# A change to a kernel

A Trainium2 kernel in raw Bass for eight cores. Each change is traced through the code before it is run; then its result is given, and at the end why.

## The inputs

From the reference program:

~~~python
kernel_name = 'mk_conv_attn_hybrid_d2_conv_nhwc256_r4_cf2033'
~~~

The reference program's inputs, by name, type and shape, before any split over the cores:

~~~text
x: float32 [8, 56, 56, 64]
L0_conv_W: float32 [64, 64]
L1_attn_g_ffn1: float32 [64]
L1_attn_b_ffn1: float32 [64]
L1_attn_g_mhsa: float32 [64]
L1_attn_b_mhsa: float32 [64]
L1_attn_g_conv: float32 [64]
L1_attn_b_conv: float32 [64]
L1_attn_g_ffn2: float32 [64]
L1_attn_b_ffn2: float32 [64]
L1_attn_g_out: float32 [64]
L1_attn_b_out: float32 [64]
L1_attn_f1_ng: float32 [64]
L1_attn_f1_nb: float32 [64]
L1_attn_f1_w1: float32 [256, 64]
L1_attn_f1_b1: float32 [256]
L1_attn_f1_w2: float32 [64, 256]
L1_attn_f1_b2: float32 [64]
L1_attn_f2_ng: float32 [64]
L1_attn_f2_nb: float32 [64]
L1_attn_f2_w1: float32 [256, 64]
L1_attn_f2_b1: float32 [256]
L1_attn_f2_w2: float32 [64, 256]
L1_attn_f2_b2: float32 [64]
L1_attn_a_ng: float32 [64]
L1_attn_a_nb: float32 [64]
L1_attn_qkv_w: float32 [192, 64]
L1_attn_qkv_b: float32 [192]
L1_attn_rel_w: float32 [4, 16]
L1_attn_out_w: float32 [64, 64]
L1_attn_out_b: float32 [64]
L1_attn_c_ng: float32 [64]
L1_attn_c_nb: float32 [64]
L1_attn_pw1_w: float32 [128, 64]
L1_attn_pw1_b: float32 [128]
L1_attn_dw_w: float32 [64, 31]
L1_attn_dw_b: float32 [64]
L1_attn_bn_g: float32 [64]
L1_attn_bn_b: float32 [64]
L1_attn_pw2_w: float32 [64, 64]
L1_attn_pw2_b: float32 [64]
L1_ffn_gate_w: float32 [64, 16]
L1_ffn_gate_b: float32 [16]
L1_ffn_w1: float32 [16, 64, 128]
L1_ffn_w2: float32 [16, 64, 128]
L1_ffn_w3: float32 [16, 128, 64]
~~~

## The kernel

This version passes the check below. Parts that the changes do not touch are left out, as marked.

~~~python
from contextlib import ExitStack
import math
import numpy as np
import concourse.bass as bass
from concourse import mybir
from concourse.alu_op_type import AluOpType as ALU
ACT = mybir.ActivationFunctionType
AX = mybir.AxisListType
F32 = mybir.dt.float32
F16 = mybir.dt.float16
U32 = mybir.dt.uint32
ds = bass.ds
NCORES, SIDE, C = 8, 56, 64
T = SIDE * SIDE
HALF = T // 2
NCH = 4
CH = HALF // NCH
# ... lines 18 to 22 left out
HEADS, HD = 4, 16
# ... lines 24 to 29 left out
ATILE, HTILE = 128, 64
QT = AW // ATILE
assert AT0[NAC] == T and AWIDTHS[0] % HTILE == 0 and all(w % ATILE == 0 for w in AWIDTHS[1:])
FK = 2
FB = 2 * FK
TAPS = 31
PAD = TAPS // 2
EXPERTS, HID = 16, 128
TRIG0, NTRIG = C, 32
ONE_ROW = TRIG0 + 24
FEAT = TRIG0 + NTRIG
# ... lines 41 to 57 left out
EPS = 1e-5
LN_T, LN_F1, LN_MHSA, LN_A, LN_CONV, LN_C, LN_FFN2, LN_F2, LN_OUT, LN_T2 = range(10)
def build(nc, x, tables, trig, iota, sel, params, dw, w_conv, w_f1u, w_f1d, w_f2u, w_f2d,
          wqk, wv, wo, w_pw1, w_pw2, w_gate, b_gate, w_e1, w_e2, w_e3, out):
    with ExitStack() as ctx:
# ... lines 63 to 73 left out
        f1u, f1d = sb("f1u", [128, FB, 128]), sb("f1d", [128, FK, C])
        f2u, f2d = sb("f2u", [128, FB, 128]), sb("f2d", [128, FK, C])
# ... lines 76 to 78 left out
        CS = {n: cscaled[:, i, :] for i, n in enumerate(("ffn1", "mhsa", "conv", "ffn2"))}
        shift = sb("shift", [C, FEAT])
# ... lines 81 to 83 left out
        e3 = sb("e3", [128, EXPERTS, C])
        sel16 = sb("sel16", [128, EXPERTS // 2, 128], F16)
        xt = sb("xt", [TOK, NHT, 128])
        X = sb("X", [128, HALF])
        U = sb("U", [128, HALF])
        G = sb("G", [128, HALF])
        Z = sb("Z", [128, HALF])
        Z2 = sb("Z2", [128, HALF])
        XHL = sb("XHL", [128, 2, T], F16)
        OS = XHL[:, :, :].rearrange("p a t -> p (a t)").bitcast(F32)
        QB = sb("QB", [128, HEADS, T], F16)
# ... lines 95 to 100 stand in the diff
        hall = sb("hall", [128, T])
        hS, QP = hall[0:FEAT, :], hall[:, :].bitcast(F16).rearrange("p (e t) -> p e t", e=2)
# ... lines 103 to 114 left out
        FA = prf[:, 0:2 * FB * CH].rearrange("p (a f n) -> p a f n", a=2, f=FB)
# ... lines 116 to 120 left out
        CI, CX = [prf[:, k * (HALF + 2 * PAD):(k + 1) * (HALF + 2 * PAD)] for k in range(2)]
        SWAPS = [slice(CH * c + 2 * PAD if c else 0, CH * (c + 1) + 2 * PAD) for c in range(NCH)]
# ... lines 123 to 130 left out
        QM = prf[:, 2 * FB * CH:2 * FB * CH + HEADS * AWIDTHS[0] // 2].bitcast(F16).rearrange("p (h n) -> p h n", h=HEADS)
# ... lines 132 to 140 left out
        ps = ctx.enter_context(nc.psum_tensor("ps", [128, 8, 512], F32))
# ... lines 142 to 144 left out
        def isem(name):
            return sem(name)
        x_turned, x_copied = isem("x_turned"), isem("x_copied")
        gn_stat, gn_step, gn_mean, gn_var, gn_sd, gn_done = [
            isem(n) for n in ("gn_stat", "gn_step", "gn_mean", "gn_var", "gn_sd", "gn_done")]
        gsq_ready, nrm_ready, nclip_ready, nsd_ready, ninv_ready, xn_ready = [
            isem(n) for n in ("gsq_ready", "nrm_ready", "nclip_ready", "nsd_ready", "ninv_ready", "xn_ready")]
        dup_ready, hi_ready, lo_ready = isem("dup_ready"), isem("hi_ready"), isem("lo_ready")
        t_ready, t_copied = isem("t_ready"), isem("t_copied")
        sim_ready, relu_ready, simsq_ready, y_part, y_added = [
            isem(n) for n in ("sim_ready", "relu_ready", "simsq_ready", "y_part", "y_added")]
        cen_ready, csq_ready, var_ready, sd_ready, rstd_ready, norm_ready = [
            isem(n) for n in ("cen_ready", "csq_ready", "var_ready", "sd_ready", "rstd_ready", "norm_ready")]
        log_kept, cen_kept, scale_kept, u_scaled = isem("log_kept"), isem("cen_kept"), isem("scale_kept"), isem("u_scaled")
        up_ready, silu_ready, down_ready, u_ready = isem("up_ready"), isem("silu_ready"), isem("down_ready"), isem("u_ready")
        feat_ready, qk_ready, qk_hi, qk_copied, low_ready, v_ready, v_copied, v_zeroed = [
            isem(n) for n in ("feat_ready", "qk_ready", "qk_hi", "qk_copied", "low_ready", "v_ready", "v_copied", "v_zeroed")]
        qm_zeroed, qm_ready, lone_set, qp_ready = isem("qm_zeroed"), isem("qm_ready"), isem("lone_set"), isem("qp_ready")
        high_landed, low_landed = isem("high_landed"), isem("low_landed")
        st_ready, exp_ready, o_part, o_copied = [isem(n) for n in ("st_ready", "exp_ready", "o_part", "o_copied")]
        max_ready, mstep, mrow_ready, mq_ready = [isem(n) for n in ("max_ready", "mstep", "mrow_ready", "mq_ready")]
        max_read = [isem("max_read_even"), isem("max_read_odd")]
        den_ready, lden_ready, rden_ready, on_ready, proj_ready = [
            isem(n) for n in ("den_ready", "lden_ready", "rden_ready", "on_ready", "proj_ready")]
        glu_ready, sig_ready, ci_ready, halo_ready, tap_done, swap_ready, half_added, pec_ready, conv_ready, act_ready, pw2_ready = [
            isem(n) for n in ("glu_ready", "sig_ready", "ci_ready", "halo_ready", "tap_done", "swap_ready", "half_added", "pec_ready", "conv_ready", "act_ready", "pw2_ready")]
        gate_ready, tanh_ready = isem("gate_ready"), isem("tanh_ready")
        route_step = [isem("route_step_first"), isem("route_step_rest")]
        tok_ready, tok_copied = isem("tok_ready"), isem("tok_copied")
        h_ready, gsilu_ready, hid_ready, eo_ready, scaled_ready, sum_done, fin_ready, fin_added = [
            isem(n) for n in ("h_ready", "gsilu_ready", "hid_ready", "eo_ready", "scaled_ready", "sum_done", "fin_ready", "fin_added")]
        dp_zeroed, dp_turned, dp_copied, spread_ready, spread_copied = [
            isem(n) for n in ("dp_zeroed", "dp_turned", "dp_copied", "spread_ready", "spread_copied")]
        shift_added, out_added = isem("shift_added"), isem("out_added")
# ... lines 179 to 185 left out
        def tb(name):
            return tab[:, TAB[name], :]
        def pc(name, n=128):
            return par[0:n, PCOL[name]:PCOL[name] + 1]
        def hcol(c):
            return slice(c * CH, (c + 1) * CH)
        def act_power(act, n, ready, logs, powers, src, dst, bias, power, count, scale=1.0):
            for c in range(count + 1):
                if c < count:
                    ready(c)
                    act.activation(SD[:, hcol(c % NCH)], src(c), ACT.Ln, bias=bias, scale=scale).then_inc(logs, 1)
# ... lines 197 to 204 left out
        with nc.Block() as block:
# ... lines 206 to 235 left out
            def _(pe):
                def supports(first, end):
                    for i, (j, p, m, h, lo) in enumerate(pieces[:end]):
                        if i >= first:
                            mm = pe.matmul(ps[p:p + m, j // TB, C * (j % TB):C * (j % TB) + C], G[:, lo:lo + m],
# ... lines 241 to 250 left out
                pe.matmul(ps[:, 4, 0:1], tb("gnmix"), gn[:, 0:1], start=True, stop=True).then_inc(gn_mean, 1)
                pe.wait_ge(gn_step, 4)
                pe.matmul(ps[:, 5, 0:1], tb("gnmix"), gn[:, 4:5], start=True, stop=True).then_inc(gn_var, 1)
# ... lines 254 to 256 left out
                for c in range(NCH):
                    pe.wait_ge(gsq_ready, c + 1)
                    pe.matmul(ps[:, 4 + c, 0:CH], tb("sum"), SQ[:, hcol(c)], start=True, stop=True).then_inc(nrm_ready, 1)
                supports(*SUPPORTS_AT[1])
                for u in range(2 * NCH):
                    c, h = u // 2, u % 2
# ... lines 263 to 271 stand in the diff
                for dst, src in first_loads:
                    act.dma_start(dst, src).then_inc(first_loaded, 16)
                act.preload_act_table_set(LN_EXP)
                for k in range(NB):
                    cols, n = bank_cols(k)
                    act.wait_ge(x_turned, k + 1)
                    act.activation(X[:, cols], ps[:, k, 0:n], ACT.Copy).then_inc(x_copied, 1)
                act.wait_ge(gn_var, 1)
                act.wait_ge(eps_made, 2)
                act.activation(gn[:, 5:6], ps[:, 5, 0:1], ACT.Ln, bias=pc("eps5")).then_inc(gn_sd, 1)
                act.wait_ge(gn_sd, 1)
                act.activation(gn[:, 6:7], gn[:, 5:6], ACT.Exp, scale=-0.5).then_inc(gn_sd, 1)
                for c in range(NCH):
                    act.wait_ge(gn_done, c + 1)
                    act.activation(SQ[:, hcol(c)], G[:, hcol(c)], ACT.Square).then_inc(gsq_ready, 1)
                act_power(act, 0, lambda c: act.wait_ge(nclip_ready, c + 1), nsd_ready, ninv_ready,
                          lambda c: SQ[:, hcol(c)], RS, 0.0, -0.5, NCH)
                for u in range(2 * NCH):
                    c, h = u // 2, u % 2
                    act.wait_ge(dup_ready, u + 1)
                    act.activation(XHL[:, 0, HALF * h + CH * c:HALF * h + CH * (c + 1)], ps[:, 4 + u % 4, 0:CH], ACT.Copy).then_inc(hi_ready, 1)
# ... lines 293 to 302 left out
            def _(dve):
                dve.memset(pc("eps5"), EPS).then_inc(eps_made, 1)
                dve.memset(pc("eps_sq"), EPS * EPS).then_inc(eps_made, 1)
# ... lines 306 to 333 left out
        with nc.Block() as block:
# ... lines 335 to 399 left out
            def _(pool):
                done = [0]
                def step(ins):
# ... lines 403 to 410 left out
                    step(pool.tensor_scalar(w, tb("center"), pc(f"g_{n}"), None, ALU.mult))
# ... lines 412 to 453 left out
            def _(dve):
                for n in range(NSIM):
# ... lines 456 to 458 left out
                    dve_square(dve, n)
# ... lines 460 to 512 stand in the diff
                        for h in range(2):
                            mm = pe.matmul(ps[64 * h:64 * h + 64, ffn_bank(c - 1) + DOWN_BANK, 0:CH], down[:, k, :], FA[:, (c - 1) % 2, FK * h + k, :],
                                           start=(k == 0), stop=(k == FK - 1))
                    mm.then_inc(down_ready, 1)
        def act_ffn(act, f, bias):
# ... lines 518 to 532 stand in the diff
            return slice(AT0[m], AT0[m] + AWIDTHS[m])
        def full_tiles(m):
# ... lines 535 to 549 left out
        def pe_max_step(pe, m, p):
            g = steps_before(m) + p
            kc, n = divmod(p, steps_per_kc(m))
            keys, bank = slice(QC * kc, QC * (kc + 1)), 3 + 2 * (g % 2)
# ... lines 554 to 556 left out
            def operands(h, queries):
# ... lines 558 to 568 left out
            else:
                for h in range(HEADS):
                    half = slice(HTILE * (h % 2), HTILE * (h % 2 + 1))
# ... lines 572 to 591 left out
        def pe_max_rows(pe, m, bank):
            pe.wait_ge(mstep, m * 4 + 4)
            for h in range(HEADS):
# ... lines 595 to 598 left out
                if half_tile(m):
                    half = slice(HTILE * (h % 2), HTILE * (h % 2 + 1))
# ... lines 601 to 603 left out
        def act_max_rows(act, m, bank):
            act.wait_ge(mrow_ready, m + 1)
            for h in range(HEADS):
                act.activation(QB[MROW:MROW + 2, h, chunk(m)], ps[32 * h:32 * h + 2, bank, 0:AWIDTHS[m]], ACT.Copy).then_inc(mq_ready, 1)
        with nc.Block() as block:
# ... lines 609 to 611 left out
            assert QKBANK[0] != VBANK[(VGROUPS - 1) % 2]
            PER_KC = steps_per_kc(0)
            assert AWIDTHS[0] <= QC
            @block.tensor
            def _(pe):
                def project(i):
                    pe.wait_ge(norm_ready, NCH * LN_A + min((QC * (i + 1) - 1) // CH + 1, NCH))
                    for part in range(2):
# ... lines 620 to 622 left out
                        pe.matmul(ps[:, QKBANK[part], 0:QC], wqk_sb[:, part, :], hS[:, QC * i:QC * (i + 1)],
                                  start=True, stop=True).then_inc(qk_ready, 1)
                def project_values(g):
                    if g >= 2:
                        pe.wait_ge(v_copied, g - 1)
# ... lines 628 to 638 stand in the diff
                pe.wait_ge(qm_ready, HEADS)
                for kc in range(NQC):
                    pe.wait_ge(qk_hi, 2 * (kc + 1))
                    for n in range(PER_KC):
# ... lines 643 to 645 left out
                        for g, step in enumerate(VALUES_AFTER):
                            if step == PER_KC * kc + n:
# ... lines 648 to 651 left out
            def _(act):
                def copy_values(k):
                    act.wait_ge(v_ready, k + 1)
                    n = min(4, KT - 4 * k)
# ... lines 656 to 672 stand in the diff
                        bank = ps[:, QKBANK[part], 0:QC]
                        act.wait_ge(qk_ready, u + 1)
# ... lines 675 to 678 left out
                for k in range(VGROUPS):
                    copy_values(k)
# ... lines 681 to 702 stand in the diff
                dve.wait_ge(qm_zeroed, 1)
                for h in range(HEADS):
                    rows = slice(SCORE_ROWS * h, SCORE_ROWS * (h + 1))
# ... lines 706 to 709 left out
            def scatter(queue, dst, k, src, landed):
                for h in range(HEADS):
                    queue.dma_start(dst[SCORE_ROWS * k:SCORE_ROWS * (k + 1), h, :],
                                    src[SCORE_ROWS * h:SCORE_ROWS * (h + 1), :]).then_inc(landed, 16)
            @block.gpsimd
            def _(pool):
                pool.memset(QM[:, :, :], 0.0).then_inc(qm_zeroed, 1)
                pool.memset(V[0:KDUP, KT - 1, :], 0.0).then_inc(v_zeroed, 1)
                for u in range(2 * NQC):
                    cols = slice(QC * (u // 2), QC * (u // 2 + 1))
# ... lines 720 to 723 left out
                for dst, k, src in ((KB, 1, LO4[1]), (QB, 2, LO4[0])):
# ... lines 725 to 847 left out
        with nc.Block() as block:
# ... lines 849 to 911 left out
            def pe_experts(pe, i, first):
                for e in range(EXPERTS):
                    pe.wait_ge(hid_ready, i * EXPERTS + e + 1)
                    s = hidden_slot(i, e)
                    if first and e == 2:
                        pe.wait_ge(lo_ready, 4 * NCH - 2)
# ... lines 918 to 924 left out
                    if e == 2 and first:
                        pe.wait_ge(lo_ready, 4 * NCH)
# ... lines 927 to 944 left out
                act.wait_ge(scaled_ready, i * PAIRS + (q + 1))
                act.activation(DB[:, q % 2, :], ps[:, 7, 0:QC], ACT.Copy).then_inc(spread_copied, 1)
# ... lines 947 to 955 stand in the diff
                        mm = pe.matmul(ps[0:TOK, GATE_BANK[group], EXPERTS * n:EXPERTS * (n + 1)], XHL[:, part, TOK * n:TOK * (n + 1)], gate16[:, :],
                                       start=(part == 0), stop=(part == 1))
# ... lines 958 to 974 left out
            def dve_scale(dve, i, q):
# ... lines 976 to 981 left out
                dve.tensor_tensor(TM[:, q % 2, :] if q else OF, DB[:, q % 2, :], ps[:, 6, 0:QC], ALU.mult).then_inc(scaled_ready, 1)
            def dve_finish(dve, i):
                dve.wait_ge(fin_ready, i + 2)
                o = OUT[:, ds(i * TC, TC), :]
                dve.tensor_tensor(o, ps[0:TOK, 7, 0:TC * C].rearrange("p (t c) -> p t c", c=C), o, ALU.add).then_inc(fin_added, 1)
            def dve_experts(dve, i, first, route=None):
                for e in range(EXPERTS):
                    dve.wait_ge(gsilu_ready, i * EXPERTS + (e + 1))
                    dve.wait_ge(eo_ready, i * PAIRS + (e // 2 + 1))
                    dve.tensor_tensor(HB[:, e % NH, :], SL[:, e % NH, :], ps[:, 2 * hidden_slot(i, e) + 1, 0:QC], ALU.mult).then_inc(hid_ready, 1)
# ... lines 992 to 998 left out
            def pool_sums(pool, i):
                for q in range(1, PAIRS - (i == NQC - 1)):
                    pool.wait_ge(sum_done, i * (PAIRS - 1) + (q + 1))
                    pool.wait_ge(scaled_ready, i * PAIRS + (q + 3))
                    pool.tensor_tensor(OF, OF, TM[:, q % 2, :], ALU.add).then_inc(sum_done, 1)
            @block.tensor
            def _(pe):
                def pe_pw2(c):
                    pe.wait_ge(act_ready, c + 1)
                    pe.matmul(ps[:, c, 0:CH], pw2_sb[:, :], Z[:, hcol(c)], start=True, stop=True).then_inc(pw2_ready, 1)
                def project(u):
                    c, h = u // 2, u % 2
                    pe.wait_ge(on_ready, u + 1)
                    pe.matmul(ps[64 * h:64 * h + 64, 4 + c, 0:CH], wo_sb[:, :], Z[:, hcol(u % 4)], start=True, stop=True).then_inc(proj_ready, 1)
                for u in range(2 * NCH):
# ... lines 1014 to 1016 left out
                    pe.matmul(ps[:, u % 4, 0:CH], tb("headsum"), OS[:, HALF * h + CH * c:HALF * h + CH * (c + 1)], start=True, stop=True).then_inc(den_ready, 1)
                    if u >= 3 and u % 2:
                        project(u - 3)
# ... lines 1020 to 1027 stand in the diff
                        mm = pe.matmul(ps[:, 4 * k + c, 0:CH], pw1_sb[:, k, :], Z2[:, hcol(c)], start=True, stop=True)
                    mm.then_inc(glu_ready, 1)
                pe.wait_ge(halo_ready, 4)
                pe.wait_ge(ci_ready, NCH)
                for c in range(NCH):
# ... lines 1033 to 1035 left out
                    for k in range(0, PE_TAPS, 2):
                        for row in range(2):
                            rows = slice(C * row, C * (row + 1))
                            for swapped in range(2):
                                out_half = 1 - row if swapped else row
                                tap, src = k + swapped, CX if swapped else CI
                                mm = pe.matmul(ps[C * out_half:C * (out_half + 1), 4 + 2 * (c % 2) + row, 0:CH], dwdiag[rows, tap, :],
                                               src[rows, CH * c + tap:CH * (c + 1) + tap], start=(k == 0), stop=(k == PE_TAPS - 2))
                    mm.then_inc(pec_ready, 1)
                    if c == 2:
                        pe_pw2(0)
# ... lines 1047 to 1066 stand in the diff
                    pe_experts(pe, i, False)
                pe_spread(pe, NQC - 1, PAIRS - 1)
# ... lines 1069 to 1071 left out
            def _(act):
                act.preload_act_table_set(LN_EXP)
                def inverse(u):
                    act.wait_ge(den_ready, u + 1)
# ... lines 1076 to 1083 stand in the diff
                act.wait_ge(halo_ready, 4)
                act.wait_ge(ci_ready, NCH)
                for cols in SWAPS:
                    for row in range(2):
                        act.activation(CX[C * row:C * (row + 1), cols], CI[C * (1 - row):C * (2 - row), cols], ACT.Copy).then_inc(swap_ready, 1)
                for c in range(NCH):
# ... lines 1090 to 1101 stand in the diff
                act.preload_act_table(ACT.Silu)
                act_tanh(act, 0)
# ... lines 1104 to 1108 left out
            def _(dve):
                def route(group, stage):
# ... lines 1111 to 1115 left out
                    if stage == "logits":
                        dve.wait_ge(gate_ready, group + 1)
                        dve.tensor_tensor(LG[:, g, :], ps[0:TOK, GATE_BANK[group], EXPERTS * g.start:EXPERTS * g.stop].rearrange("p (n e) -> p n e", e=EXPERTS),
                                          wide(gateb[0:TOK, :].unsqueeze(1)), ALU.add).then_inc(done, 1)
                    elif stage in ("max0", "max1"):
# ... lines 1121 to 1134 left out
                    elif stage == "weights":
                        dve.wait_ge(tanh_ready, group + 1)
                        for k, half in enumerate((0.5, -0.5)):
                            dve.tensor_scalar(gw[:, 2 + k, g], gw[:, 1, g], half, 0.5, ALU.mult, ALU.add).then_inc(done, 1)
                        dve.wait_ge(done, 7)
                        for k, dst in enumerate((DP, OH)):
                            dve.tensor_tensor(dst[:, g, :], wide(iota_sb[0:TOK, :].unsqueeze(1)), wide(topf[:, g, k:k + 1]), ALU.is_equal).then_inc(done, 1)
                    elif stage == "products":
                        for k, dst in enumerate((DP, OH)):
                            dve.wait_ge(done, 8 + k)
                            dve.tensor_tensor(dst[:, g, :], dst[:, g, :], wide(gw[:, 2 + k, g].unsqueeze(2)), ALU.mult).then_inc(done, 1)
                    else:
                        dve.wait_ge(done, 11)
                        dve.tensor_tensor(DP[:, g, :], DP[:, g, :], OH[:, g, :], ALU.add).then_inc(done, 1)
# ... lines 1149 to 1153 left out
                def add_projection(c):
                    dve.wait_ge(proj_ready, 2 * c + 2)
                    dve.scalar_tensor_tensor(U[:, hcol(c)], ps[:, 4 + c, 0:CH], pc("out_b"), U[:, hcol(c)], ALU.add, ALU.add).then_inc(u_ready, 1)
                for u in range(2 * NCH):
# ... lines 1158 to 1161 left out
                    dve.tensor_tensor(Z[:, hcol(u % 4)], OS[:, HALF * h + CH * c:HALF * h + CH * (c + 1)], SQ[:, hcol(u % 4)], ALU.mult).then_inc(on_ready, 1)
                    if u >= 5 and u % 2:
# ... lines 1164 to 1171 stand in the diff
                    dve.wait_ge(sig_ready, c + 1)
                    dve.scalar_tensor_tensor(CI[:, PAD + CH * c:PAD + CH * (c + 1)], ps[:, c, 0:CH], pc("pw1_ba"), SQ[:, hcol(c)], ALU.add, ALU.mult).then_inc(ci_ready, 1)
                dve.wait_ge(ci_ready, NCH)
                dve.tensor_copy(CI[0:64, PAD + HALF:], CI[64:128, PAD:2 * PAD]).then_inc(halo_ready, 1)
                dve.tensor_copy(CI[64:128, 0:PAD], CI[0:64, HALF:HALF + PAD]).then_inc(halo_ready, 1)
# ... lines 1177 to 1181 left out
                def tap(pair, n):
                    k = PE_TAPS + n
                    for c in (2 * pair, 2 * pair + 1):
                        cols = slice(CH * c + k, CH * (c + 1) + k)
                        if n == 0:
                            dve.tensor_scalar(G[:, hcol(c)], CI[:, cols], dw_sb[:, k:k + 1], None, ALU.mult).then_inc(tap_done, 1)
                        else:
                            dve.wait_ge(tap_done, taps_done(pair, n - 1) - (c % 2 == 0))
                            dve.scalar_tensor_tensor(G[:, hcol(c)], CI[:, cols], dw_sb[:, k:k + 1], G[:, hcol(c)], ALU.mult, ALU.add).then_inc(tap_done, 1)
                def add_tensor_taps(c):
                    dve.wait_ge(pec_ready, c + 1)
                    dve.wait_ge(tap_done, taps_done(c // 2, DVE_TAPS - 1))
                    dve.tensor_tensor(G[:, hcol(c)], ps[:, 4 + 2 * (c % 2), 0:CH], G[:, hcol(c)], ALU.add).then_inc(half_added, 1)
                    dve.wait_ge(half_added, c + 1)
                    dve.tensor_tensor(G[:, hcol(c)], ps[:, 5 + 2 * (c % 2), 0:CH], G[:, hcol(c)], ALU.add).then_inc(conv_ready, 1)
                def add_pw2(c):
                    dve.wait_ge(pw2_ready, c + 1)
                    dve.scalar_tensor_tensor(U[:, hcol(c)], ps[:, c, 0:CH], pc("pw2_b"), U[:, hcol(c)], ALU.add, ALU.add).then_inc(u_ready, 1)
# ... lines 1200 to 1207 left out
                add_pw2(0)
                add_pw2(1)
# ... lines 1210 to 1224 stand in the diff
                    dve.tensor_tensor(XHL[:, 1, cols], ps[:, 4 + u % 4, 0:CH], XHL[:, 0, cols], ALU.subtract).then_inc(lo_ready, 1)
                    for stage in ROUTE_AFTER_DUP.get(u, ()):
# ... lines 1227 to 1231 left out
                dve_finish(dve, NQC - 1)
            @block.gpsimd
# ... lines 1234 to 1240 stand in the diff
                    pool_sums(pool, i)
            @block.sync
            def _(sp):
                for i in range(NQC):
                    sp.wait_ge(fin_added, i + 2)
                    tiles = slice(TC * i, TC * (i + 1))
# ... lines 1247 to 1252 left out
def _tables():
    p = np.arange(128)
    half, ch = p // C, p % C
    same_half = half[:, None] == half[None, :]
    t = np.zeros((128, len(TABLES), 128), np.float32)
    t[:, TAB["ident"]] = np.eye(128)
    t[:, TAB["center"]] = np.eye(128) - same_half / C
# ... lines 1260 to 1281 left out
def _layout(d):
# ... lines 1283 to 1290 left out
    def up(w):
# ... lines 1292 to 1325 left out
    conv = np.asarray(d["L0_conv_W"])
# ... lines 1327 to 1349 left out
~~~

## The check

Each version is built for the chip and then run in the instruction-level simulator with its race detector on. The run must end, and the outputs must be finite and agree with the reference within bounds. A version can fail by a data race, a semaphore race, a deadlock, NaN or inf, wrong values, a read of memory that it has not written, or a refusal by the build. The simulator fills memory that was never written with NaN and refuses most reads of bytes that still belong to an earlier tile.

## Change 1, to the kernel above

~~~diff
--- before.py
+++ after.py
@@ -95,6 +95,7 @@
         KB = sb("KB", [128, HEADS, T], F16)
         DPX = QB[0:TOK, 0:2, :].rearrange("p h t -> p (h t)")[:, 0:NTT * 128].rearrange("p (n e) -> p n e", e=128)
         DPT = QB[:, 2, :]
+        CE = QB[:, 0, :].bitcast(F32)
         SQ = QB[:, 1, :].bitcast(F32)
         SD = QB[:, 2, :].bitcast(F32)
         RS = QB[:, 3, :].bitcast(F32)
@@ -263,9 +264,10 @@
                     if u == 0:
                         pe.wait_ge(gn_done, 1)
                     pe.wait_ge(xn_ready, c + 1)
-                    if u >= 4:
-                        pe.wait_ge(lo_ready, u - 3)
-                    pe.matmul(ps[:, 4 + u % 4, 0:CH], tb(f"dup{h}"), Z[:, hcol(c)], start=True, stop=True).then_inc(dup_ready, 1)
+                    if u >= 4 and h == 0:
+                        pe.wait_ge(lo_ready, u - 2)
+                    half = slice(C * h, C * (h + 1))
+                    pe.matmul(ps[:, 4 + u % 4, 0:CH], tb(f"dup{h}")[half], Z[half, hcol(c)], start=True, stop=True).then_inc(dup_ready, 1)
                 supports(*SUPPORTS_AT[2])
             @block.scalar
             def _(act):
@@ -460,53 +462,90 @@
                     if n == SHIFT_AT + 1:
                         dve_shifts(dve)
                 dve_add(dve, NCH - 1)
-        PE_NORM = "c0 c1 c2 v0 c3 v1 v2 v3".split()
-        ACT_NORM = "s0 s1 s2 l0 s3 e0 l1 e1 l2 e2 l3 e3".split()
-        def pe_norm(pe, n, src, ready=None, base=0, centering=tb("center")):
-            for step in PE_NORM:
-                c = int(step[1])
-                if step[0] == "c":
+        PE_PAIR = "c0 c1 v0 c2 v1 c3 v2 C0 v3 C1 V0 C2 V1 C3 V2 V3".split()
+        ACT_PAIR = "s0 l0 e0 s2 l1 e1 l2 e2 S0 l3 e3 L0 E0 S2 L1 E1 L2 E2 L3 E3".split()
+        DVE_PAIR = "k1 s1 n0 k3 s3 n1 n2 K1 S1 n3 N0 K3 S3 N1 N2 N3".split()
+        def step_of(n, step):
+            return n + step[0].isupper(), step[0].lower(), int(step[1])
+        def pe_norm_pair(pe, n, src, src2, centering2, ready=None, base=0, ready2=None, base2=0):
+            for step in PE_PAIR:
+                m, what, c = step_of(n, step)
+                if what == "c" and m == n:
                     if ready is not None:
                         pe.wait_ge(ready, base + c + 1)
-                    pe.matmul(ps[:, c, 0:CH], centering, src[:, hcol(c)], start=True, stop=True).then_inc(cen_ready, 1)
+                    pe.matmul(ps[:, c, 0:CH], tb("center"), src[:, hcol(c)], start=True, stop=True).then_inc(cen_ready, 1)
+                elif what == "c":
+                    pe.wait_ge(ready2, base2 + c + 1)
+                    pe.matmul(ps[:, c, 0:CH], centering2, src2[:, hcol(c)], start=True, stop=True).then_inc(cen_ready, 1)
                 else:
-                    pe.wait_ge(csq_ready, NCH * n + c + 1)
+                    pe.wait_ge(csq_ready, NCH * m + c + 1)
+                    if m > n:
+                        pe.wait_ge(sd_ready, NCH * n + c + 1)
                     pe.matmul(ps[:, 4 + c, 0:CH], tb("mean"), SQ[:, hcol(c)], start=True, stop=True).then_inc(var_ready, 1)
-        def act_norm(act, n, shift=None, bias="eps5", scale=1.0):
-            for step in ACT_NORM:
-                c = int(step[1])
-                if step[0] == "s":
-                    act.wait_ge(cen_ready, NCH * n + c + 1)
-                    act.activation(SQ[:, hcol(c)], ps[:, c, 0:CH], ACT.Square, **({"bias": pc(shift)} if shift else {})).then_inc(csq_ready, 1)
-                elif step[0] == "l":
-                    act.wait_ge(var_ready, NCH * n + c + 1)
-                    act.activation(SD[:, hcol(c)], ps[:, 4 + c, 0:CH], ACT.Ln, bias=pc(bias), scale=scale).then_inc(sd_ready, 1)
+        def act_square(act, n, c, shift=None):
+            act.wait_ge(cen_ready, NCH * n + c + 1)
+            act.activation(SQ[:, hcol(c)], ps[:, c, 0:CH], ACT.Square, **({"bias": pc(shift)} if shift else {})).then_inc(csq_ready, 1)
+        def act_log(act, n, c, bias="eps5", scale=1.0):
+            act.wait_ge(var_ready, NCH * n + c + 1)
+            act.activation(SD[:, hcol(c)], ps[:, 4 + c, 0:CH], ACT.Ln, bias=pc(bias), scale=scale).then_inc(sd_ready, 1)
+        def act_rstd(act, n, c):
+            act.wait_ge(sd_ready, NCH * n + c + 1)
+            act.activation(RS[:, hcol(c)], SD[:, hcol(c)], ACT.Exp, scale=-0.5).then_inc(rstd_ready, 1)
+        def act_norm_pair(act, n, shift=None):
+            for step in ACT_PAIR:
+                m, what, c = step_of(n, step)
+                if what == "l":
+                    act_log(act, m, c)
+                elif what == "e":
+                    act_rstd(act, m, c)
                 else:
-                    act.wait_ge(sd_ready, NCH * n + c + 1)
-                    act.activation(RS[:, hcol(c)], SD[:, hcol(c)], ACT.Exp, scale=-0.5).then_inc(rstd_ready, 1)
+                    act_square(act, m, c, shift if m > n else None)
+        def dve_keep(dve, n, c, dst, shift=None):
+            dve.wait_ge(cen_ready, NCH * n + c + 1)
+            if shift:
+                dve.tensor_scalar(dst[:, hcol(c)], ps[:, c, 0:CH], pc(shift), None, ALU.add).then_inc(cen_kept, 1)
+            else:
+                dve.tensor_copy(dst[:, hcol(c)], ps[:, c, 0:CH]).then_inc(cen_kept, 1)
+        def kept_by(n, c):
+            return NCH + 2 * (n - 1) + (c + 1) // 2 if n else c + 1
+        def dve_square_kept(dve, n, c, src):
+            dve.wait_ge(cen_kept, kept_by(n, c))
+            dve.tensor_tensor(SQ[:, hcol(c)], src[:, hcol(c)], src[:, hcol(c)], ALU.mult).then_inc(csq_ready, 1)
         def dve_norm_chunk(dve, n, dst, c, shift=None):
             dve.wait_ge(rstd_ready, NCH * n + c + 1)
-            if shift:
+            if c % 2:
+                dve.wait_ge(cen_kept, kept_by(n, c))
+                dve.tensor_tensor(dst[:, hcol(c)], CE[:, hcol(c)], RS[:, hcol(c)], ALU.mult).then_inc(norm_ready, 1)
+            elif shift:
                 dve.scalar_tensor_tensor(dst[:, hcol(c)], ps[:, c, 0:CH], pc(shift), RS[:, hcol(c)], ALU.add, ALU.mult).then_inc(norm_ready, 1)
             else:
                 dve.tensor_tensor(dst[:, hcol(c)], ps[:, c, 0:CH], RS[:, hcol(c)], ALU.mult).then_inc(norm_ready, 1)
-        def dve_norm(dve, n, dst, shift=None):
-            for c in range(NCH):
-                dve_norm_chunk(dve, n, dst, c, shift)
+        def dve_norm_pair(dve, n, dst, dst2, shift):
+            for step in DVE_PAIR:
+                m, what, c = step_of(n, step)
+                if what == "k":
+                    dve_keep(dve, m, c, CE, shift if m > n else None)
+                elif what == "s":
+                    dve_square_kept(dve, m, c, CE)
+                elif m == n:
+                    dve_norm_chunk(dve, n, dst, c)
+                else:
+                    dve_norm_chunk(dve, m, dst2, c, shift)
         def ffn_bank(c):
             return 4 * ((c + 1) % 2)
         def pe_ffn(pe, f, n, up, down):
             for c in range(NCH + 1):
                 if c < NCH:
                     pe.wait_ge(norm_ready, NCH * n + c + 1)
-                    for k in range(FB):
+                    for k in UP_ORDER:
+                        half = slice(C * (k // FK), C * (k // FK + 1))
                         if c == 0:
-                            pe.wait_ge(sd_ready, NCH * n + k + 1)
+                            pe.wait_ge(sd_ready, NCH * n + min(k + 2, NCH))
                         elif c == 1:
                             pe.wait_ge(norm_ready, NCH * n + max(k, c) + 1)
                         elif k == DOWN_BANK:
                             pe.wait_ge(u_ready, FFN_U[f] + c - 1)
-                        pe.matmul(ps[:, ffn_bank(c) + k, 0:CH], up[:, k, :], Z2[:, hcol(c)], start=True, stop=True).then_inc(up_ready, 1)
+                        pe.matmul(ps[:, ffn_bank(c) + k, 0:CH], up[half, k, :], Z2[half, hcol(c)], start=True, stop=True).then_inc(up_ready, 1)
                 if c >= 1:
                     pe.wait_ge(silu_ready, NCH * f + c)
                     for k in range(FK):
@@ -518,15 +557,17 @@
             for c in range(NCH):
                 if c >= 2:
                     act.wait_ge(down_ready, NCH * f + c - 1)
-                for k in range(FB):
-                    act.wait_ge(up_ready, FB * (NCH * f + c) + k + 1)
+                for n, k in enumerate(UP_ORDER):
+                    act.wait_ge(up_ready, FB * (NCH * f + c) + n + 1)
                     a = act.activation(FA[:, c % 2, k, :], ps[:, ffn_bank(c) + k, 0:CH], ACT.Silu, bias=pc(f"{bias}_{k % FK}"))
                 a.then_inc(silu_ready, 1)
         def dve_ffn(dve, f, bias):
             for c in range(NCH):
                 dve.wait_ge(down_ready, NCH * f + c + 1)
                 dve.scalar_tensor_tensor(U[:, hcol(c)], ps[:, ffn_bank(c) + DOWN_BANK, 0:CH], pc(bias), U[:, hcol(c)], ALU.add, ALU.add).then_inc(u_ready, 1)
+        UP_ORDER = [FK * h + k for k in range(FK) for h in range(2)]
         DOWN_BANK = FB - 1
+        assert UP_ORDER[-1] == DOWN_BANK
         FFN_U = [0, 3 * NCH]
         PROJ_U, CONV_U = NCH, 2 * NCH
         def chunk(m):
@@ -628,11 +669,9 @@
                     for j in range(4 * g, min(4 * g + 4, KT)):
                         mm = pe.matmul(ps[:, VBANK[g % 2], 128 * (j % 4):128 * (j % 4) + 128], hS[:, key0(j):key0(j) + 128], wv_sb[:, :], start=True, stop=True)
                     mm.then_inc(v_ready, 1)
-                pe_norm(pe, LN_T, X)
-                pe_norm(pe, LN_F1, Z, cen_kept, 0, CS["ffn1"])
+                pe_norm_pair(pe, LN_T, X, Z, CS["ffn1"], ready2=norm_ready)
                 pe_ffn(pe, 0, LN_F1, f1u, f1d)
-                pe_norm(pe, LN_MHSA, U, u_ready, 0)
-                pe_norm(pe, LN_A, Z, norm_ready, NCH * LN_MHSA, CS["mhsa"])
+                pe_norm_pair(pe, LN_MHSA, U, Z, CS["mhsa"], u_ready, 0, norm_ready, NCH * LN_MHSA)
                 project(0)
                 project(1)
                 pe.wait_ge(norm_ready, NCH * (LN_A + 1))
@@ -656,17 +695,28 @@
                     m = KDUP if n == 1 else 0
                     act.activation(V[m:128, 4 * k:4 * k + n, :], ps[m:128, VBANK[k % 2], 0:128 * n].rearrange("p (j n) -> p j n", n=128), ACT.Copy).then_inc(v_copied, 1)
                 act.preload_act_table_set(LN_EXP)
-                act_norm(act, LN_T, bias="eps_sq", scale=1.0 + EPS)
-                for c in range(NCH):
-                    act.activation(G[:, hcol(c)], ps[:, 4 + c, 0:CH], ACT.Ln, bias=pc("eps5")).then_inc(log_kept, 1)
-                act_norm(act, LN_F1, "cb_ffn1")
+                for step in ACT_PAIR:
+                    m, what, c = step_of(LN_T, step)
+                    if what == "e":
+                        act_rstd(act, m, c)
+                    elif what == "s":
+                        if m == LN_F1:
+                            act_square(act, m, c, "cb_ffn1")
+                            continue
+                        act.wait_ge(cen_kept, kept_by(m, c))
+                        act.activation(SQ[:, hcol(c)], U[:, hcol(c)], ACT.Square).then_inc(csq_ready, 1)
+                    elif m == LN_F1:
+                        act_log(act, m, c)
+                    else:
+                        act.wait_ge(var_ready, NCH * m + c + 1)
+                        act.activation(G[:, hcol(c)], ps[:, 4 + c, 0:CH], ACT.Ln, bias=pc("eps5")).then_inc(log_kept, 1)
+                        act_log(act, m, c, "eps_sq", 1.0 + EPS)
                 for c in range(NCH):
                     act.wait_ge(log_kept, c + 1)
                     act.activation(G[:, hcol(c)], G[:, hcol(c)], ACT.Exp, scale=-0.5).then_inc(scale_kept, 1)
                 act_ffn(act, 0, "f1_b1")
                 act.preload_act_table_set(LN_EXP)
-                act_norm(act, LN_MHSA)
-                act_norm(act, LN_A, "cb_mhsa")
+                act_norm_pair(act, LN_MHSA, "cb_mhsa")
                 for i in range(NQC):
                     for part in range(2):
                         u = 2 * i + part
@@ -681,22 +731,44 @@
                 act_max_rows(act, 0, QKBANK[0])
             @block.vector
             def _(dve):
-                for c in range(NCH):
-                    dve.wait_ge(rstd_ready, c + 1)
-                    dve.tensor_tensor(Z[:, hcol(c)], ps[:, c, 0:CH], RS[:, hcol(c)], ALU.mult).then_inc(norm_ready, 1)
-                    dve.tensor_copy(U[:, hcol(c)], ps[:, c, 0:CH]).then_inc(cen_kept, 1)
-                dve_norm(dve, LN_F1, Z2, "cb_ffn1")
+                for step in "u0 u1 s1 u2 n0 u3 s3 n1 n2 K1 S1 n3 N0 K3 S3 N1 N2 N3".split():
+                    m, what, c = step_of(LN_T, step)
+                    if what == "u":
+                        dve_keep(dve, m, c, U)
+                    elif what == "k":
+                        dve_keep(dve, m, c, CE, "cb_ffn1")
+                    elif what == "s":
+                        dve_square_kept(dve, m, c, CE if m == LN_F1 else U)
+                    elif m == LN_F1:
+                        dve_norm_chunk(dve, m, Z2, c, "cb_ffn1")
+                    else:
+                        dve.wait_ge(rstd_ready, c + 1)
+                        dve.wait_ge(cen_kept, kept_by(m, c))
+                        dve.tensor_tensor(Z[:, hcol(c)], U[:, hcol(c)], RS[:, hcol(c)], ALU.mult).then_inc(norm_ready, 1)
                 for c in range(NCH):
                     dve.wait_ge(scale_kept, c + 1)
                     dve.wait_ge(cen_kept, c + 1)
                     dve.tensor_tensor(U[:, hcol(c)], U[:, hcol(c)], G[:, hcol(c)], ALU.mult).then_inc(u_scaled, 1)
                 dve.wait_ge(u_scaled, NCH)
                 dve_ffn(dve, 0, "f1_b2")
-                dve_norm(dve, LN_MHSA, Z)
-                for c in range(NCH):
+                for step in DVE_PAIR:
+                    m, what, c = step_of(LN_MHSA, step)
+                    if what == "k":
+                        dve_keep(dve, m, c, CE, "cb_mhsa" if m == LN_A else None)
+                        continue
+                    if what == "s":
+                        dve_square_kept(dve, m, c, CE)
+                        continue
+                    if m == LN_MHSA:
+                        dve_norm_chunk(dve, m, Z, c)
+                        continue
                     dve.wait_ge(rstd_ready, NCH * LN_A + c + 1)
                     for h in range(2):
                         r = slice(64 * h, 64 * h + 64)
+                        if c % 2:
+                            dve.wait_ge(cen_kept, kept_by(LN_A, c))
+                            dve.tensor_tensor(hS[0:64, HALF * h + CH * c:HALF * h + CH * (c + 1)], CE[r, hcol(c)], RS[r, hcol(c)], ALU.mult).then_inc(norm_ready if h else feat_ready, 1)
+                            continue
                         dve.scalar_tensor_tensor(hS[0:64, HALF * h + CH * c:HALF * h + CH * (c + 1)], ps[r, c, 0:CH],
                                                  par[r, PCOL["cb_mhsa"]:PCOL["cb_mhsa"] + 1], RS[r, hcol(c)], ALU.add, ALU.mult).then_inc(norm_ready if h else feat_ready, 1)
                 dve.wait_ge(qk_hi, 1)
@@ -947,9 +1019,9 @@
             def act_tanh(act, group):
                 act.wait_ge(route_step[group], 3)
                 act.activation(gw[:, 1, ROUTED[group]], gw[:, 0, ROUTED[group]], ACT.Tanh, scale=0.5).then_inc(tanh_ready, 1)
-            DUPS = [(0, 0), (1, 0), (0, 1), (1, 1), (2, 0), (2, 1), (3, 0), (3, 1)]
-            GATED = 5
-            ROUTE_AFTER_DUP = {4: ("logits",), 5: ("max0", "max1"), 6: ("index0", "index1"), 7: ("weights", "products", "operands")}
+            DUPS = [(c, h) for c in range(NCH) for h in range(2)]
+            GATED = 6
+            ROUTE_AFTER_DUP = {5: ("logits",), 6: ("max0", "max1"), 7: ("index0", "index1", "weights", "products", "operands")}
             def pe_gates(pe, group):
                 for n in range(NTT)[ROUTED[group]]:
                     for part in range(2):
@@ -1020,8 +1092,7 @@
                         project(u - 2)
                 project(2 * NCH - 2)
                 project(2 * NCH - 1)
-                pe_norm(pe, LN_CONV, U, u_ready, PROJ_U)
-                pe_norm(pe, LN_C, Z, norm_ready, NCH * LN_CONV, CS["conv"])
+                pe_norm_pair(pe, LN_CONV, U, Z, CS["conv"], u_ready, PROJ_U, norm_ready, NCH * LN_CONV)
                 for c in range(NCH):
                     pe.wait_ge(norm_ready, NCH * LN_C + c + 1)
                     for k in range(2):
@@ -1047,20 +1118,19 @@
                         pe_pw2(1)
                 pe_pw2(2)
                 pe_pw2(3)
-                pe_norm(pe, LN_FFN2, U, u_ready, CONV_U)
-                pe_norm(pe, LN_F2, Z, norm_ready, NCH * LN_FFN2, CS["ffn2"])
+                pe_norm_pair(pe, LN_FFN2, U, Z, CS["ffn2"], u_ready, CONV_U, norm_ready, NCH * LN_FFN2)
                 pe_ffn(pe, 1, LN_F2, f2u, f2d)
-                pe_norm(pe, LN_OUT, U, u_ready, FFN_U[1])
-                pe_norm(pe, LN_T2, X, out_added, 0)
+                pe_norm_pair(pe, LN_OUT, U, X, tb("center"), u_ready, FFN_U[1], out_added, 0)
                 pe.wait_ge(sd_ready, NCH * (LN_T2 + 1))
                 for u, (c, h) in enumerate(DUPS):
                     pe.wait_ge(norm_ready, NCH * LN_T2 + c + 1)
-                    if u >= 4:
-                        pe.wait_ge(lo_ready, 2 * NCH + u - 3)
+                    if u >= 4 and h == 0:
+                        pe.wait_ge(lo_ready, 2 * NCH + u - 2)
                     if u == GATED:
-                        pe.wait_ge(lo_ready, 2 * NCH + 2)
+                        pe.wait_ge(lo_ready, 2 * NCH + 3)
                         pe_gates(pe, 0)
-                    pe.matmul(ps[:, 4 + u % 4, 0:CH], tb(f"dup{h}"), Z[:, hcol(c)], start=True, stop=True).then_inc(dup_ready, 1)
+                    half = slice(C * h, C * (h + 1))
+                    pe.matmul(ps[:, 4 + u % 4, 0:CH], tb(f"dup{h}")[half], Z[half, hcol(c)], start=True, stop=True).then_inc(dup_ready, 1)
                 pe.wait_ge(route_step[0], 1)
                 pe_experts(pe, 0, True)
                 for i in range(1, NQC):
@@ -1076,8 +1146,7 @@
                     if u >= NCH:
                         act.wait_ge(on_ready, u - NCH + 1)
                 act_power(act, 0, inverse, lden_ready, rden_ready, lambda u: ps[:, u % 4, 0:CH], SQ, 0.0, -1.0, 2 * NCH)
-                act_norm(act, LN_CONV)
-                act_norm(act, LN_C, "cb_conv")
+                act_norm_pair(act, LN_CONV, "cb_conv")
                 for c in range(NCH):
                     act.wait_ge(glu_ready, c + 1)
                     act.activation(SQ[:, hcol(c)], ps[:, 4 + c, 0:CH], ACT.Sigmoid, bias=pc("pw1_bg")).then_inc(sig_ready, 1)
@@ -1090,12 +1159,10 @@
                     act.wait_ge(conv_ready, c + 1)
                     act.activation(Z[:, hcol(c)], G[:, hcol(c)], ACT.Silu, bias=pc("bn_bias"), scale=pc("bn_scale")).then_inc(act_ready, 1)
                 act.preload_act_table_set(LN_EXP)
-                act_norm(act, LN_FFN2)
-                act_norm(act, LN_F2, "cb_ffn2")
+                act_norm_pair(act, LN_FFN2, "cb_ffn2")
                 act_ffn(act, 1, "f2_b1")
                 act.preload_act_table_set(LN_EXP)
-                act_norm(act, LN_OUT)
-                act_norm(act, LN_T2)
+                act_norm_pair(act, LN_OUT)
                 for u, (c, h) in enumerate(DUPS):
                     act.wait_ge(dup_ready, 2 * NCH + u + 1)
                     act.activation(XHL[:, 0, HALF * h + CH * c:HALF * h + CH * (c + 1)], ps[:, 4 + u % 4, 0:CH], ACT.Copy).then_inc(hi_ready, 1)
@@ -1164,8 +1231,7 @@
                         add_projection((u - 5) // 2)
                 for c in range(2, NCH):
                     add_projection(c)
-                dve_norm(dve, LN_CONV, Z)
-                dve_norm(dve, LN_C, Z2, "cb_conv")
+                dve_norm_pair(dve, LN_CONV, Z, Z2, "cb_conv")
                 dve.memset(CI[0:64, 0:PAD], 0.0).then_inc(halo_ready, 1)
                 dve.memset(CI[64:128, PAD + HALF:], 0.0).then_inc(halo_ready, 1)
                 for c in range(NCH):
@@ -1210,15 +1276,20 @@
                 add_tensor_taps(3)
                 add_pw2(2)
                 add_pw2(3)
-                dve_norm(dve, LN_FFN2, Z)
-                dve_norm(dve, LN_F2, Z2, "cb_ffn2")
+                dve_norm_pair(dve, LN_FFN2, Z, Z2, "cb_ffn2")
                 dve_ffn(dve, 1, "f2_b2")
-                for c in range(NCH):
-                    dve_norm_chunk(dve, LN_OUT, Z, c)
-                    dve.wait_ge(norm_ready, NCH * LN_OUT + c + 1)
-                    dve.wait_ge(shift_added, c + 1)
-                    dve.scalar_tensor_tensor(X[:, hcol(c)], Z[:, hcol(c)], pc("g_out"), X[:, hcol(c)], ALU.mult, ALU.add).then_inc(out_added, 1)
-                dve_norm(dve, LN_T2, Z)
+                for step in DVE_PAIR:
+                    m, what, c = step_of(LN_OUT, step)
+                    if what == "k":
+                        dve_keep(dve, m, c, CE)
+                    elif what == "s":
+                        dve_square_kept(dve, m, c, CE)
+                    else:
+                        dve_norm_chunk(dve, m, Z, c)
+                    if what == "n" and m == LN_OUT:
+                        dve.wait_ge(norm_ready, NCH * LN_OUT + c + 1)
+                        dve.wait_ge(shift_added, c + 1)
+                        dve.scalar_tensor_tensor(X[:, hcol(c)], Z[:, hcol(c)], pc("g_out"), X[:, hcol(c)], ALU.mult, ALU.add).then_inc(out_added, 1)
                 for u, (c, h) in enumerate(DUPS):
                     cols = slice(HALF * h + CH * c, HALF * h + CH * (c + 1))
                     dve.wait_ge(hi_ready, 2 * NCH + u + 1)
@@ -1234,7 +1305,7 @@
             def _(pool):
                 for c in range(NCH):
                     pool.tensor_scalar(X[:, hcol(c)], X[:, hcol(c)], pc("b_out"), None, ALU.add).then_inc(shift_added, 1)
-                pool.wait_ge(var_ready, NCH * (LN_T2 + 1))
+                pool.wait_ge(norm_ready, NCH * (LN_T2 + 1))
                 pool.memset(DPX[:, :, :], 0.0).then_inc(dp_zeroed, 1)
                 pool.wait_ge(dp_zeroed, 1)
                 for i in range(0, NQC):
~~~

### Trace

1. Hunks in order.
 - Adds `CE = QB[:, 0, :].bitcast(F32)`.
 - Block 1 duplicates: the operands become 64-row halves, and the `lo_ready` wait moves to h == 0 only.
 - `pe_norm`, `act_norm` and `dve_norm` become pair schedules. Squares of chunks 0 and 2 stay on ACT, while squares of 1 and 3 move to DVE through `CE`. These touch `ps[0..7]`, SQ, SD, RS, `csq_ready`, `cen_kept` and `norm_ready`.
 - `pe_ffn` and `act_ffn`: `UP_ORDER`, 64-row operands, and a changed `sd_ready` wait.
 - LN_T/LN_F1: U holds the kept centered values, and G takes the second logarithm early.
 - LN_MHSA/LN_A write hS, partly from CE.
 - Tail: `DUPS`, `GATED` and `ROUTE_AFTER_DUP` change, and the pool's DPX wait becomes `norm_ready`.

2. Size of CE. QB rows hold T = 3136 fp16 values, which is 6272 bytes or 1568 fp32 values. HALF is 1568, so `hcol(3)` = 1176..1567 fits. CE chunks 1 and 3 are written by `dve_keep` before `dve_norm_chunk` and `dve_square_kept` read them, each behind `cen_kept`. No unwritten read is found.

3. Count of `cen_kept`. LN_T: u0..u3 give 1..4, and `kept_by(0, c)` is c + 1. LN_F1: K1 gives 5 and K3 gives 6; `kept_by(1, 1)` = 4 + 0 + 1 = 5 and `kept_by(1, 3)` = 6. LN_MHSA (n = 2): 4 + 2 + 1 = 7, then 8. LN_T2 (n = 9): 4 + 16 + 2 = 22, and the total is 4 + 9·2 = 22. All increments come from DVE, in queue order. The counts agree.

4. Block 1 duplicates: can banks be overwritten early? At u = 4 (h = 0) the wait is `lo_ready` 2, so the subtractions of u = 0 and 1 are done and banks 4 and 5 are free; u = 5 uses bank 5 without a wait of its own. At u = 6 the wait is 4, which covers banks 6 and 7. Half 0 uses PE rows 0-63 and half 1 rows 64-127, so they are different row tiles. Consecutive ones write different banks (4, 5, 6, 7), as the PSUM page requires of row tiles.

5. FFN up matmuls. `UP_ORDER` = [0, 2, 1, 3], with halves 0, 1, 0, 1 and four separate banks. For c = 0 the banks are 4 + k, whose last reader is the Ln of chunk k; the waits `sd_ready` 2, 4, 3, 4 each cover at least k + 1. For c = 1 the banks are 0 + k. The waits are `norm_ready` 2, 3, 2, 4 above the base, so bank k's norm is done. For c = 2, k = 3 waits on `u_ready` for the down bank. ACT waits by n in the same order and ends on bank 3, so the final `silu_ready` follows all four. This holds.

6. Deadlock test of a pair.
 - PE does c0 and c1, then v0, which needs `csq_ready` 1. ACT s0 needs only `cen_ready` 1 (in LN_T `cen_kept` 1, from DVE's u0). l0 and e0 follow, which releases DVE n0.
 - c2 is issued after v0, and v1 needs csq 2, which s0 and s1 give. c3 follows, and k3 and s3 on DVE need it. v2 needs 3.
 - C0 needs `norm_ready` 1 from n0, which comes after e0. v3 needs csq 4. C1 needs n1, which follows e1. V0 needs 5, and S0 needs only C0.
 - K1 needs C1 and comes after n2, which needs e2 and so v2. S2 on ACT needs C2, which needs n2; e3 before it needs v3.
 - No cycle appears.

7. Bank sharing between ACT and DVE. For even chunks ACT squares `ps[:, c]` and DVE's norm reads it only after `rstd_ready`. For odd chunks only DVE reads it. In LN_T only DVE reads banks 0-3, and ACT squares U. Overwriting bank c by C-c waits for `norm_ready` c + 1, and in LN_OUT for `out_added` c + 1, which comes after it. Banks 4-7 wait on `sd_ready`, and the added Ln into G precedes that Ln on ACT. The banks are kept apart.

8. Who increments `csq_ready`? In `act_square`, and in the LN_T loop itself for that norm's s0 and s2: `ACT.Square ... .then_inc(csq_ready, 1)` on ACT for s0, s2, S0, S2. In `dve_square_kept`: `ALU.mult).then_inc(csq_ready, 1)` on DVE for s1, s3, S1, S3. PE waits `csq_ready, NCH * m + c + 1` and reads `SQ[:, hcol(c)]`. Previously ACT alone raised it, in chunk order. Is there an order between the two engines' increments?

9. First trip, LN_T. ACT s0 waits `cen_kept` 1 and then squares `U[:, 0:392]`. DVE does u0, u1, then s1 with `cen_kept` 2. Nothing in DVE's u1 or s1 waits for s0: no `csq_ready`, `rstd_ready` or ACT semaphore stands before n0. If ACT is slow, s1 can finish first. Then `csq_ready` is 1, PE's v0 wait for 1 passes, and it reads `SQ[:, 0:392]`, which ACT may still be writing. The wait meant for s0 can be met by s1.

10. Middle trip, v2 with value 3. DVE's s3 follows n0 and k3; n0 needs only e0. ACT's s2 comes after e0. Both become free after e0, so s2 and s3 are unordered, and 3 can be reached by s0, s1, s3. PE issues v2 after c3, and c3 waits for nothing of s2. This is the same fault.

11. Second norm, V0 with value 5. S0 needs C0; S1 needs C1 and K1. PE issues C1 before V0, and C1 waits `norm_ready` 2, not S0. So S1 may count as the fifth. In the last pair, LN_OUT/LN_T2, C1 waits `out_added` 2, which also says nothing of ACT's S0. Values 2 and 4 need both engines' earlier squares, so the even counts are sound. The odd counts are not.

12. Is another wait before v0 enough? `pe_norm_pair` for m == n has only the `csq_ready` wait before `tb("mean")`. Nothing closes it. Expected durations favour s0, since it starts after u0 while s1 starts after u1, so the values would probably come out right. The ordering is still unproved.

13. Remaining places. In the tail, `DUPS` gives (0,0), (0,1), (1,0); the gate needs (1,0), hence +3, and the u = 6 wait of +4 covers it. The logits after u = 5 need PE's gates, which need only lo 4. No cycle. The DPX memset waits for all LN_T2 norms, after the last read of CE and RS. The `scatter` calls that write QB head 0 near LN_A are in left-out lines and stay unjudged.

14. Weighing. Addresses, banks and counts hold where printed. The fault is the shared `csq_ready`: ACT and DVE raise it with no order between them, and PE's wait for 1 in the first pair can be met by either. It is present structurally on every run, and the possible SQ data race is its consequence. On the likely timing s0 arrives first, so the forecast is a semaphore race report rather than wrong values.

Verdict before the run: it fails with a semaphore race (chance of passing: 10 in 100).

### Result

The version failed with a semaphore race.

~~~text
SemaphoreRace: DVE (I-2549) increments semaphore 134:csq_ready from 1 to 2 and is not ordered after PE (I-2063)'s wait for it >= 1, which can be met by Activation (I-2341) (incremented it to 1) and also by this update: on hardware the wait may pass after either.
~~~

## Trying a fix

Steps 8 and 9 found this. In the message DVE (I-2549) is s1, Activation (I-2341) is s0, and PE (I-2063) is v0, whose wait for `csq_ready` >= 1 either can meet. The odd counts of steps 10 and 11 need the same cure: one semaphore per squaring engine.

~~~diff
--- before.py
+++ after.py
@@ -158,4 +158,5 @@
             isem(n) for n in ("cen_ready", "csq_ready", "var_ready", "sd_ready", "rstd_ready", "norm_ready")]
         log_kept, cen_kept, scale_kept, u_scaled = isem("log_kept"), isem("cen_kept"), isem("scale_kept"), isem("u_scaled")
+        csq_kept = isem("csq_kept")
         up_ready, silu_ready, down_ready, u_ready = isem("up_ready"), isem("silu_ready"), isem("down_ready"), isem("u_ready")
         feat_ready, qk_ready, qk_hi, qk_copied, low_ready, v_ready, v_copied, v_zeroed = [
@@ -479,5 +480,5 @@
                     pe.matmul(ps[:, c, 0:CH], centering2, src2[:, hcol(c)], start=True, stop=True).then_inc(cen_ready, 1)
                 else:
-                    pe.wait_ge(csq_ready, NCH * m + c + 1)
+                    pe.wait_ge(csq_kept if c % 2 else csq_ready, NCH // 2 * m + c // 2 + 1)
                     if m > n:
                         pe.wait_ge(sd_ready, NCH * n + c + 1)
@@ -511,5 +512,5 @@
         def dve_square_kept(dve, n, c, src):
             dve.wait_ge(cen_kept, kept_by(n, c))
-            dve.tensor_tensor(SQ[:, hcol(c)], src[:, hcol(c)], src[:, hcol(c)], ALU.mult).then_inc(csq_ready, 1)
+            dve.tensor_tensor(SQ[:, hcol(c)], src[:, hcol(c)], src[:, hcol(c)], ALU.mult).then_inc(csq_kept, 1)
         def dve_norm_chunk(dve, n, dst, c, shift=None):
             dve.wait_ge(rstd_ready, NCH * n + c + 1)
~~~

ACT alone raises `csq_ready` for chunks 0 and 2, DVE alone raises `csq_kept` for 1 and 3. Each norm adds two to each, in queue order, so PE's counts 2m + 1 and 2m + 2 name exactly one square and add no cycle. The new risks are one more semaphore and any left-out wait on the old `csq_ready` counts. A hidden race of `CE` with left-out writers of `QB` head 0 also remains possible; passing is more likely. Chance of passing: 82 in 100.

The patched version passed the check.

The run confirms that separate semaphores leave no race reported and no deadlock in the simulator; the patched version was not run on a chip. It cures the fault: each PE wait names one producer's count. It gives up one more semaphore and no printed overlap, since no engine gains a wait. It also mends the even counts that the try left unnamed. The printed lines show no other place to mend. The risks that the forecast placed in left-out lines did not show.

## Why change 1 failed

The rule is that a wait for a count is sound only if no increment outside the counted ones can stand in for one of them: each such increment must be ordered after the wait or after the increments that it counts. The message reports an increment that breaks this rule; the programming model adds that engines are unsynchronized. Before the change ACT alone raised `csq_ready`, in queue order. A chip would be exposed too: v0 could read `SQ[:, 0:392]` before ACT has written it (not run).

The trace in hindsight. Steps 8 and 9 decided it. Step 11 is false in "the even counts are sound". Outside the first pair, ACT's s2 waits only for its own `cen_ready` count, and PE issues c2 before v1, so s0 and s2 can make the count of 2 without DVE's s1. The count of 4 fails in every pair: PE issues C0 before v3, and C0 needs nothing on DVE later than n0 and, in the last pair, its `out_added`, which DVE runs before s3. So s0, s1, s2 and S0 can make 4. For the first norm of a pair the value 2 is sound only in the first pair, where u2 follows s1 on DVE. For the second norm the matching wait, V1's (6 in the first pair), fails in every pair: C2 needs only steps that DVE runs before K1 and S1, so S0 and S2 can meet it without S1. The patched version has none of these. Step 12's durations are a guess. Step 13's gate needs rest partly on left-out lines. The pass supports the deadlock and bank steps in the simulator only.

To carry over. When a change moves some increments of a counting semaphore to a second engine, check for each waited value whether a different set of increments could reach it, even values as well as odd, or give each engine its own semaphore.
